# A change to a kernel

A Trainium2 kernel in raw Bass. Each change is traced through the code before it is run; then its result is given, and at the end why.

## The inputs

The reference program's inputs, by name, type and shape:

~~~text
L0_attn_hidden_states: float32 [8, 256, 512]
L0_attn_qkv_w: float32 [12288, 512]
L0_attn_out_w: float32 [512, 4096]
L0_attn_gate_w: float32 [4096, 512]
L0_attn_norm_w: float32 [4096]
L0_ffn_router_w: float32 [512, 16]
L0_ffn_router_b: float32 [16]
L0_ffn_router_bias: float32 [16]
L0_ffn_ew1: float32 [16, 512, 128]
L0_ffn_eb1: float32 [16, 128]
L0_ffn_ew2: float32 [16, 512, 128]
L0_ffn_eb2: float32 [16, 128]
L0_ffn_ew3: float32 [16, 128, 512]
L0_ffn_eb3: float32 [16, 512]
L0_ffn_sw1: float32 [512, 256]
L0_ffn_sb1: float32 [256]
L0_ffn_sw2: float32 [512, 256]
L0_ffn_sb2: float32 [256]
L0_ffn_sw3: float32 [256, 512]
L0_ffn_sb3: float32 [512]
L1_attn_Wqkv: float32 [512, 384]
L1_attn_bqkv: float32 [384]
L1_attn_Wo: float32 [128, 512]
L1_attn_bo: float32 [512]
L1_ffn_A: float32 [64, 16, 512]
L1_ffn_B: float32 [64, 512, 16]
L1_ffn_Wr: float32 [64, 512]
~~~

## The kernel

This version passes the check below. Parts that the changes do not touch are left out, as marked.

~~~python
import math
from contextlib import ExitStack
import numpy as np
import concourse.bass as bass
from concourse import mybir
F32 = mybir.dt.float32
F32R = mybir.dt.float32r
I32 = mybir.dt.int32
ALU = mybir.AluOpType
ACT = mybir.ActivationFunctionType
AX_X = mybir.AxisListType.X
P = 128
B, S, D = 8, 256, 512
T = B * S
NT = T // P
KC = D // P
GT = 512
NG = T // GT
TPG = GT // P
EPS = 1e-5
H, DH = 32, 128
# ... lines 22 to 38 left out
CHOSEN = 2
# ... lines 40 to 72 left out
        ins = pe.matmul(out, wl, mh, start=False, stop=stop and i == n - 1, skip_group_check=True)
# ... lines 74 to 86 left out
        slot_of = top.enter_context(nc.sbuf_tensor("slot_of", [P, CHOSEN, NT], I32))
# ... lines 88 to 101 left out
class Routing:
# ... lines 103 to 105 left out
        self.lg, self.sc, self.m0, self.m1 = (
            work[:, i * n:(i + 1) * n].rearrange("p (t e) -> p t e", e=E) for i in range(4))
# ... lines 108 to 123 left out
        first = self.weight[:, 0:n].unsqueeze(1).to_broadcast(full)
# ... lines 125 to 129 left out
    def scores(self, v):
        over_e = [P, NT, E]
        self.chain = c = Chain(v, self.v_side)
        v.wait_ge(self.dma_side, 32)
        c.link(v.tensor_tensor(self.lg, self.logits, self.b.unsqueeze(1).to_broadcast(over_e), ALU.add))
        c.link(v.tensor_reduce(self.red, self.lg, AX_X, ALU.max))
        v.tensor_tensor(self.lg, self.lg, self.red.unsqueeze(2).to_broadcast(over_e),
                        ALU.subtract).then_inc(self.v_shift, 1)
        c.link(v.tensor_scalar(self.weight, self.consts[:, C_TILE:C_TILE + E], -1.0, float(E), ALU.mult, ALU.add))
# ... lines 139 to 200 left out
    def place(self, v, slot_of, ready):
# ... lines 202 to 248 left out
ORDER = (1, 5, 6, 2, 7, 3, 4)
WBLK = 2 * P
WSEC = 7 * WBLK
RAW = 2 * SEC
HT = T // 2
HTILES = HT // P
UNITS = NP_
TOTAL = {"pe_p": 456, "pe_s": 128, "pe_av": 64, "pe_out": 136, "pe_sums": 1, "a_c": 388, "a_sq": 64,
         "a_yh": 68, "a_root2": 1, "w_hi": 294, "w_lo": 294, "v_c": 128, "v_mask": 128, "v_y": 64, "v_yl": 68, "v_acc": 128,
# ... lines 258 to 273 stand in the diff
    def __init__(self, kind, m=0):
        self.kind, self.m = kind, m
        self.front, self.first, self.second, self.even, self.odd, self.end = (
            kind.startswith(k) for k in ("front", "first", "second", "even", "odd", "end"))
# ... lines 278 to 280 left out
        self.takes = self.since(0, 22, 44, 30, 48)
# ... lines 282 to 296 left out
    def split(self, what):
        return self.splits + self.SPLIT[self.kind][what]
    def summed(self, what):
        return self.sums + self.SUMMED[self.kind][what]
# ... lines 301 to 304 left out
    def place(self, what):
        return self.PLACE[self.kind][what]
# ... lines 307 to 311 left out
        return 1 if self.front else 2 if self.first or what in ("g", "v") else 3
    def section(self, j):
        return j + (1 if self.odd else 0)
FRONT = [Round(f"front{h}") for h in range(2)]
FIRST, SECOND, END = (Round(k) for k in ("first", "second", "end"))
def zero(n):
    return isinstance(n, int) and n == 0
def attention(nc, ctx, x_tiles, xn_dram, x1_dram, token_slots, w_pairs, o_pairs, decay, norm_w, router_w,
# ... lines 320 to 322 left out
    def sb(name, shape, dt=F32):
        return ctx.enter_context(nc.sbuf_tensor(name, shape, dt))
    def sem(name):
        return ctx.enter_context(nc.semaphore(name))
# ... lines 327 to 345 left out
    qT = sb("qT", [P, 2, HT])
    kt_at = nc.sbuf_base
    kT = sb("kT", [P, 2, HT])
    gT = sb("gT", [P, 2, HT])
    vt_at = nc.sbuf_base
    vt = sb("vt", [P, HTILES, 2 * DH])
    vt_odd = [nc.alloc_sbuf_tensor_at(f"vt_odd{g}", [P, TPG, 2 * DH], F32, offset=at + 4 * 2 * GT)
# ... lines 353 to 355 left out
    ms2 = sb("ms2", [P, 2, P])
    msh = sb("msh", [P, 2, S], F32R)
    dcur = sb("dcur", [P, 2, S])
    q_lo, k_lo = (nc.alloc_sbuf_tensor_at(n, [P, 2, HT], F32R, offset=at) for n, at in (("q_lo", qt_at), ("k_lo", kt_at)))
    v_lo = nc.alloc_sbuf_tensor_at("v_lo", [P, HTILES, 2 * DH], F32R, offset=vt_at)
    v_odd_lo = [nc.alloc_sbuf_tensor_at(f"v_odd_lo{g}", [P, TPG, 2 * DH], F32R, offset=at + 4 * 2 * GT)
# ... lines 362 to 366 left out
    t5 = sb("t5", [P, GT])
# ... lines 368 to 430 left out
        def low(self, v, n):
            i, k = self.item(n)
            v.wait_ge(x_a_xh, 16 * self.m + n + 1)
            v.tensor_tensor(xl(i)[:, k, :], self.bank(n)[:], xh[:, i, k, :].bitcast(F32), ALU.subtract).then_inc(x_v_xl, 1)
# ... lines 435 to 467 left out
        def statistics(self, v, tiles, first=0, arrived=None):
# ... lines 469 to 502 left out
    with ExitStack() as inner:
        ps = [inner.enter_context(nc.psum_tensor(f"bank{i}", [P, GT], F32)) for i in range(8)]
        pj, sc, ot, op = ps[0:3], ps[3:5], ps[5], ps[6:8]
# ... lines 506 to 521 left out
        pe_p, pe_s, pe_av, pe_out, pe_sums = (sem(n) for n in ("pe_p", "pe_s", "pe_av", "pe_out", "pe_sums"))
        a_c, a_sq, a_yh, a_root2, w_hi = (sem(n) for n in ("a_c", "a_sq", "a_yh", "a_root2", "w_hi"))
        a_s, v_s = sem("a_s"), sem("v_s")
        v_c, v_mask, v_y, v_yl, v_acc, v_sh, v_var2, v_fin, v_chain, v_nw = (
            sem(n) for n in ("v_c", "v_mask", "v_y", "v_yl", "v_acc", "v_sh", "v_var2", "v_fin", "v_chain",
                             "v_nw"))
# ... lines 528 to 633 left out
        def half(h):
            last = h == 1
            def wait(eng, sem_, n):
                eng.wait_ge(sem_, n + h * TOTAL.get(sem_.name, 0))
            if last:
                router = Routing(logits, rrows, consts, far[:, 4 * D:8 * D], small, sem)
                v_masks, pe_pre, v_slots, v_gates = (sem(n) for n in ("v_masks", "pe_pre", "v_slots", "v_gates"))
# ... lines 641 to 663 left out
            V_ORDER = (0, 3, 2, 1)
# ... lines 665 to 672 left out
            def taken_n(r, what, j):
                if r.end:
                    return r.takes + ("ab", "t5", "a", "c").index(what) + 4 * j + 1
                if what == "v":
                    if r.first and j in early:
                        return (6 if last else 0) + j + 1
                    return r.takes + 19 + (j if r.first else V_ORDER.index(j))
                return r.takes + j * 6 + ("ab", "t5", "a", "e", "c", "b").index(what) + 1 + ahead(r, j)
# ... lines 681 to 691 left out
            def sync(sp):
                lead, rest = experts["sync"](sp) if last else (None, None)
                def run(r):
# ... lines 695 to 727 left out
                    if not r.first:
                        wait(sp, v_mask, 8 * n)
                        sp.dma_start(dcur[:], decay[n][:, :, 0:S]).then_inc(dma_d, 16)
# ... lines 731 to 738 left out
                    if r.even:
# ... lines 740 to 745 stand in the diff
                        wait(sp, dma_o, 16 * UNITS)
                        sp.dma_start(so_in, shared_o).then_inc(dma_o, 16)
                    if r.even:
# ... lines 749 to 784 left out
            def tensor(pe):
# ... lines 786 to 841 left out
                def project_v(r, i):
# ... lines 843 to 851 left out
                    elif i == 3:
                        wait(pe, a_c, taken_n(r, "v", 1))
                    for s in range(2):
# ... lines 855 to 857 left out
                        for k in range(KC):
                            b = (k // 2) * 2 + t // TPG
                            c = slice(3 * WSEC + k * 2 * P, 3 * WSEC + (k + 1) * 2 * P)
                            parts.append((xh[:, b, k % 2, tok], xl(b)[:, k % 2, tok], wh[:, c], wl[:, c]))
# ... lines 862 to 878 stand in the diff
                        ins = three_passes(pe, sc[0][:, i * S:(i + 1) * S],
                                           [(kh[:, i, :], k_lo[:, hd, s0:s0 + P], qh[:, i, :], q_lo[:, hd, s0:s0 + S])],
                                           i == 0, True)
# ... lines 882 to 894 stand in the diff
                        else:
                            low, v1 = v_lo[:, 2 * b, c], vt[:, 2 * b + 1, c]
                        three_passes(pe, out, [(vh[:, i, :], low, msh[:, i, :], ms_lo[:, i, :])], True, False)
                        ins = pe.matmul(out[:, P:S], v1, ms2[:, i, :], start=False, stop=True, skip_group_check=True)
                    ins.then_inc(pe_av, 1)
                def project_out(r, t):
# ... lines 901 to 921 left out
                def section(r, j, *ks):
                    for k in ks:
                        product(r, j, k)
                def run(r):
                    if r.first:
# ... lines 927 to 943 left out
                        section(r, 0, 6)
                        blocks[h].by_token(pe, ot)
                        section(r, 0, *ORDER[3:])
                        if last:
# ... lines 948 to 954 stand in the diff
                            wait(pe, v_masks, 1)
# ... lines 956 to 992 stand in the diff
                        if r.end:
                            for t in range(TPG, HTILES):
                                if not last:
                                    for i in ((0, 1, 2, 3), (4, 5), (6, 7), ())[t - TPG]:
                                        if i % 4 == 0:
                                            wait(pe, dma_rows[i // 4], 16 * TPG)
                                        if i in (2, 3):
                                            wait(pe, a_c, taken_n(END, "ac"[i - 2], 1))
# ... lines 1001 to 1028 stand in the diff
                    ins = pe.matmul(ot[:, t:t + 1], sqacc[:, t * P:(t + 1) * P], ones, start=True, stop=True)
                ins.then_inc(pe_sums, 1)
# ... lines 1031 to 1034 left out
                def shared_out(t):
                    if t == 0:
                        wait(pe, w_lo, END.split("so"))
# ... lines 1038 to 1073 left out
            def scalar(a):
                lead, rest = experts["scalar"](a) if last else (None, None)
                def dest(j, what):
                    if j >= 3:
                        to = {"a": vt[:, 0:TPG, :], "c": vt[:, TPG:HTILES, :], "b": vt_odd[0], "e": vt_odd[1]}[what]
                        return to[:, 2 * (j - 3):2 * (j - 2), :].rearrange("p t c -> p (t c)")
                    hd = j
                    first, second = (gT[:, 0, :], gT[:, 1, :]) if j == 2 else (qT[:, hd, :], kT[:, hd, :])
                    return {"a": first[:, 0:GT], "c": first[:, GT:HT], "b": second[:, 0:GT], "e": second[:, GT:HT]}[what]
                def take(r, j, what):
                    if what == "ab":
# ... lines 1085 to 1091 left out
                        elif not r.end:
                            wait(a, a_c, taken_n(r, "b", j - 1))
                        if j and r.end:
                            wait(a, v_sh, 2)
                        a.copy(pj[1][:], pj[0][:]).then_inc(a_c, 1)
                        return
                    if what == "t5":
                        wait(a, pe_p, product_n(r, j, 5))
                        if j:
                            wait(a, a_c, taken_n(r, "c", j - 1))
                        elif not r.first:
                            wait(a, a_c, r.takes)
                        if j and r.end:
# ... lines 1105 to 1114 stand in the diff
                    if r.end:
                        a.activation(ysc[j]["ac".index(what)], src[:], ACT.Silu, bias=sbias[:, j:j + 1]).then_inc(a_c, 1)
                    else:
                        a.activation(dest(j, what), src[:], ACT.Tanh if j == 2 else ACT.Silu,
                                     scale=0.5 if j == 2 else 1.0).then_inc(a_c, 1)
                def take_v(r, i):
                    wait(a, pe_p, values_n(r, i))
                    if r.second and i != V_ORDER[3]:
                        wait(a, pe_p, values_n(r, V_ORDER[2]))
                    to = (vt_odd[i // 2], 2 * i % TPG) if r.second else (vt, 2 * i)
                    a.activation(to[0][:, to[1]:to[1] + 2, :].rearrange("p t c -> p (t c)"), pj[(0, 2, 1, 2)[i]][:],
                                 ACT.Silu).then_inc(a_c, 1)
                def square(u, g):
                    wait(a, v_y, 4 * u + g + 1)
                    wait(a, p_sq, 4 * u + g + 1)
                    a.activation(sq[:], ot[:], ACT.Square).then_inc(a_sq, 1)
                def y_high(u, g):
                    if g == 2:
                        wait(a, pe_out, 8 * u + TPG)
                    a.activation(yh[g % 2][:], yf[:], ACT.Identity, scale=nwcur[:, g % 2:g % 2 + 1]).then_inc(a_yh, 1)
                def split(r, what, *pieces):
                    for i in pieces:
                        cols = piece(r.place(what), i)
                        if i == 0 and what == "v":
                            wait(a, dma_w[3], 16 * r.arrived(what))
                        elif i == 0:
                            wait(a, p_comb, r.summed(what))
                        a.copy(wh[:, cols], w_in[:, cols]).then_inc(w_hi, 1)
                def split_o(n, i):
                    if i == 0:
                        wait(a, dma_o, n * 16 + 16)
# ... lines 1146 to 1167 stand in the diff
                    wait(a, v_mask, u * 8 + (2 * g + 2))
                    a.copy(msh[:], ms[:]).then_inc(a_s, 1)
                def gates_high(g):
                    if g == 0:
                        wait(a, pe_s, 8 * UNITS)
                    a.wait_ge(pe_gt, g + 1)
                    a.copy(gate_t[:, g * GT:(g + 1) * GT], sc[g % 2][0:GROWS, :]).then_inc(a_gt, 1)
                def run(r):
                    u = r.u
                    if r.first:
                        if not last:
# ... lines 1179 to 1189 left out
                            for i in range(12, 16):
                                blocks[0].high(a, i)
# ... lines 1192 to 1204 stand in the diff
                        blocks[h].take_route(a, 1, sc[1])
                        if not last:
                            for norm in later:
                                norm.roots(a)
# ... lines 1209 to 1278 stand in the diff
                        gates_high(2)
                        gates_high(3)
                        return
                    if r.end:
                        wait(a, pe_p, product_n(r, 1, 4))
                        for i in range(2):
                            split_o(UNITS, i)
                        return
# ... lines 1287 to 1316 stand in the diff
                        split(r, "k", 0, 1)
# ... lines 1318 to 1332 stand in the diff
                            take(r, j, "b")
                            split(r, what, 3)
# ... lines 1335 to 1363 left out
                for what in "qk":
                    for i in range(4):
                        cols = piece(FRONT[1].place(what), i)
                        if i == 0:
                            a.wait_ge(p_comb, TOTAL["p_comb"] + FRONT[1].summed(what))
                        a.copy(wh[:, cols], w_in[:, cols]).then_inc(w_hi, 1)
# ... lines 1370 to 1407 stand in the diff
                        wait(v, pe_p, product_n(r, j, 6))
                        wait(v, a_c, taken_n(r, "t5", j))
                        v.tensor_tensor(pj[2][:], pj[1][:], t5[:], ALU.add).then_inc(v_c, 1)
                    else:
                        wait(v, pe_p, product_n(r, j, 7))
                        v.tensor_tensor(t5[:], pj[1][:], t5[:], ALU.add).then_inc(v_c, 1)
# ... lines 1414 to 1422 left out
                def y_low(u, g):
                    wait(v, a_yh, 4 * u + g + 1)
                    v.scalar_tensor_tensor(yl[g % 2][:], yf[:], nwcur[:, g % 2:g % 2 + 1], yh[g % 2][:].bitcast(F32),
                                           ALU.mult, ALU.subtract).then_inc(v_yl, 1)
# ... lines 1427 to 1432 left out
                def add_out(u, t):
                    wait(v, pe_out, 8 * u + t + 1)
                    if zero(u):
                        if t == 0 and not last:
                            v.wait_ge(dma_xn, 16 * NT)
                        if t == 2 and last:
                            v.wait_ge(v_gates, 1)
                        v.tensor_copy(now[:, t, :], op[t % 2][:]).then_inc(v_acc, 1)
                        return
                    v.tensor_tensor(now[:, t, :], op[t % 2][:], now[:, t, :], ALU.add).then_inc(v_acc, 1)
                def gates_low(g):
                    v.wait_ge(a_gt, g + 1)
                    low = gate_t[32:64, g * GT:(g + 1) * GT]
# ... lines 1446 to 1456 left out
                def mean_square():
                    wait(v, pe_sums, 1)
                    v.tensor_scalar(mean, ot[:, 0:HTILES], 1.0 / (H * DH), EPS, ALU.mult, ALU.add).then_inc(v_var2, 1)
                def low_shared(g, i):
                    wait(v, a_yh, 4 * UNITS + 2 * g + i + 1)
# ... lines 1462 to 1467 stand in the diff
                        if not last:
# ... lines 1469 to 1483 left out
                        summed(r, 1, "e")
                        if last:
                            router.masks(v, v_masks)
# ... lines 1487 to 1547 stand in the diff
                            gates_low(3)
                        if end:
# ... lines 1550 to 1554 left out
                            for t in range(TPG, HTILES):
# ... lines 1556 to 1560 left out
                                add_out(u, t)
                                if t == TPG + 1 and not last:
# ... lines 1563 to 1584 stand in the diff
                        for i in range(2):
# ... lines 1586 to 1592 left out
                def finish(t):
                    wait(v, v_acc, 8 * UNITS - HTILES + t + 1)
                    wait(v, pe_out, 8 * UNITS + (2 * t + 1 if last else t + 1))
# ... lines 1596 to 1629 left out
            def gpsimd(pool):
                def add(r, what, half=h):
                    place = r.place(what)
                    pool.wait_ge(dma_w[place], (r.arrived(what) * 16) + half * TOTAL[f"dma_w{place}"])
                    add_up(pool, place, p_comb, r.summed(what) - 4 + half * TOTAL["p_comb"])
                def low(r, what, half=h):
                    pieces = 2 if what == "v" else 4
                    for i in range(pieces):
                        pool.wait_ge(w_hi, r.split(what) + (half * TOTAL["w_hi"] - pieces + i + 1))
                        cols = piece(r.place(what), i)
                        pool.tensor_tensor(wl[:, cols], w_in[:, cols], wh[:, cols].bitcast(F32), ALU.subtract).then_inc(
                            w_lo, 1)
                def add_low(r, what, half=h):
                    add(r, what, half)
                    low(r, what, half)
                def low_o(r, what="o"):
                    high, out, src = (soh, sol, so_in) if what == "so" else (oh, ol, o_in)
                    for i in range(2):
                        c = slice(i * GT, (i + 1) * GT)
                        wait(pool, w_hi, r.split(what) + (i - 1))
                        pool.tensor_tensor(out[:, c], src[:, c], high[:, c].bitcast(F32), ALU.subtract).then_inc(w_lo, 1)
                def add_squares(u, g):
                    wait(pool, a_sq, 4 * u + g + 1)
                    wait(pool, p_sq, 4 * u + g + 1)
                    c = slice((g // 2) * GT, (g // 2 + 1) * GT)
                    pool.tensor_tensor(sqacc[:, c], sqacc[:, c], sq[:], ALU.add).then_inc(p_sq, 1)
                def run(r):
# ... lines 1657 to 1692 left out
                    sends = last and not r.second
                    if sends:
                        pick(u, 0 if r.last() else n)
# ... lines 1696 to 1718 stand in the diff
                        low(r, "v1")
                    else:
                        low(r, "q")
# ... lines 1722 to 1727 left out
                    if r.second and last:
                        pool.wait_ge(v_slots, 1)
# ... lines 1730 to 1799 left out
    end = at
# ... lines 1801 to 1828 left out
    pe_xt, pe_h, pe_o, a_hi, a_hi3, a_xh, a_s, a_hh, a_y, v_lo, v_xl, v_hf, v_hl, v_y, p_lo3, p_cur, p_clear = (
        sem(n) for n in ("pe_xt", "pe_h", "pe_o", "a_hi", "a_hi3", "a_xh", "a_s", "a_hh", "a_y", "v_lo", "v_xl",
                         "v_hf", "v_hl", "v_y", "p_lo3", "p_cur", "p_clear"))
# ... lines 1832 to 1848 left out
    def wait(eng, sem_, n):
        if not isinstance(n, int) or n > 0:
            eng.wait_ge(sem_, n)
# ... lines 1852 to 2044 left out
    end = at
# ... lines 2046 to 2068 left out
    vt = sb("l1_v", [P, TPG, DH])
# ... lines 2070 to 2130 left out
    for what, g, i in events:
        if what in ("qkv", "part", "hid"):
# ... lines 2133 to 2135 left out
        if what not in ("qkv", "part", "hid") and what not in quiet:
# ... lines 2137 to 2162 left out
        for what, g, i in events:
# ... lines 2164 to 2261 left out
        for what, g, i in events:
# ... lines 2263 to 2323 left out
        for what, g, i in events:
# ... lines 2325 to 2557 left out
~~~

## The check

Each version is built for the chip and then run in the instruction-level simulator with its race detector on. The run must end, and the outputs must be finite and agree with the reference within bounds. A version can fail by a data race, a semaphore race, a deadlock, NaN or inf, wrong values, a read of memory that it has not written, or a refusal by the build. The simulator fills memory that was never written with NaN and refuses most reads of bytes that still belong to an earlier tile.

## Change 1, to the kernel above

~~~diff
--- before.py
+++ after.py
@@ -258,16 +258,17 @@
          "v_sh": 4, "a_s": 256, "v_s": 256, "v_var2": 1, "v_fin": 8, "x_fin": 8, "v_nw": 16, "p_comb": 256, "p_sq": 65,
          "dma_w0": 16 * 24, "dma_w1": 16 * 17, "dma_w2": 16 * 16, "dma_w3": 16 * 23, "dma_o": 16 * 17, "dma_d": 256,
          "dma_again0": 64, "dma_again1": 64}
-ITEMS = ((0, 0), (0, 1), (1, 0), (1, 1), (0, 2), (0, 3), (1, 2), (1, 3))
+GROUP_OF = ((0, 0), (1, 0), (0, 2), (1, 2))
+PIECE_N, SCORE_N = (1, 2, 5, 7), (3, 4, 6, 8)
 class Round:
     SPLIT = {"front0": {"v": 2, "q": 6, "k": 10, "g": 14}, "front1": {"q": 4, "k": 8, "v": 10, "g": 14},
              "first": {"q": 4, "k": 8}, "second": {"o": 2, "g": 6, "v": 8, "q": 12, "k": 16},
-             "even": {"g": 4, "o": 6, "v0": 10, "v1": 14, "q": 18, "k": 22}, "odd": {"o": 2, "g": 6, "q": 10, "k": 14},
+             "even": {"o": 2, "g": 6, "v0": 10, "v1": 14, "q": 18, "k": 22}, "odd": {"o": 2, "g": 6, "q": 10, "k": 14},
              "end": {"o": 2, "so": 4}}
     SUMMED = {"front0": {"q": 4, "k": 8, "g": 12}, "front1": {"q": 4, "k": 8, "g": 12}, "first": {"q": 4, "k": 8},
               "second": {"g": 4, "q": 8, "k": 12}, "even": {"g": 4, "v0": 8, "v1": 12, "q": 16, "k": 20},
               "odd": {"g": 4, "q": 8, "k": 12}}
-    READY = {"second": (-4, 0, 6, 8), "even": (-4, 0, 4, 14), "odd": (-4, 0, 6), "end": (-4, 0)}
+    READY = {"second": (-4, 0, 6, 8), "even": (-4, 0, 6, 14), "odd": (-4, 0, 6), "end": (-4, 0)}
     PLACE = {"front0": {"q": 0, "k": 1, "g": 2, "v": 3}, "front1": {"q": 0, "k": 1, "g": 2, "v": 3},
              "first": {"q": 0, "k": 1}, "second": {"g": 2, "v": 3, "q": 0, "k": 1},
              "even": {"g": 2, "v0": 3, "v1": 0, "q": 1, "k": 2}, "odd": {"g": 3, "q": 0, "k": 1}}
@@ -740,6 +741,8 @@
                         bring(sp, r, "k", pair_section(n + 1, 1))
                     elif not r.last():
                         bring(sp, SECOND if r.first else Round("even", r.m + 1), "g", pair_section(n + 1, 2))
+                    if not r.first:
+                        wait(sp, pe_out, 8 * r.u + 8)
                     sp.dma_start(o_in[:], o_pairs[n]).then_inc(dma_o, 16)
                     if r.last():
                         wait(sp, w_lo, END.splits)
@@ -862,17 +865,17 @@
                         ins = three_passes(pe, pj[bank][:, s * 2 * P:(s + 1) * 2 * P], parts, s == 0, True)
                     ins.then_inc(pe_p, 1)
                 def pieces(u, g, r=None):
-                    hd, b = ITEMS[2 * g]
+                    hd, b = GROUP_OF[g]
                     if r:
-                        wait(pe, a_c, taken_n(r, "b", 0))
-                    if r is None or not r.first:
-                        wait(pe, v_mask, u * 8 + (2 * g - 1))
+                        wait(pe, a_c, taken_n(r, "b", 1))
+                    if g >= 2:
+                        wait(pe, v_mask, u * 8 + (2 * g - 3))
                     for i in range(2):
-                        c = slice((b + i) * S + P, (b + i + 1) * S)
-                        ins = pe.matmul(sc[1][:, i * P:(i + 1) * P], kT[:, hd, c], qT[:, hd, c], start=True, stop=True)
+                        c, to = slice((b + i) * S + P, (b + i + 1) * S), (g % 2) * 2 + i
+                        ins = pe.matmul(sc[1][:, to * P:(to + 1) * P], kT[:, hd, c], qT[:, hd, c], start=True, stop=True)
                     ins.then_inc(pe_s, 1)
                 def scores(u, g):
-                    hd, b = ITEMS[2 * g]
+                    hd, b = GROUP_OF[g]
                     wait(pe, v_s, u * 16 + (4 * g + 2))
                     for i in range(2):
                         s0 = (b + i) * S
@@ -882,13 +885,11 @@
                     ins.then_inc(pe_s, 1)
                 def values(r, g):
                     u = r.u
-                    if g == 0:
-                        wait(pe, a_c, r.takes)
-                    else:
+                    if g or not zero(u):
                         wait(pe, a_sq, 4 * u + g)
                     wait(pe, v_s, u * 16 + (4 * g + 4))
                     for i in range(2):
-                        hd, b = ITEMS[2 * g + i]
+                        hd, b = GROUP_OF[g][0], GROUP_OF[g][1] + i
                         c, out = slice(hd * DH, (hd + 1) * DH), ot[:, (b % 2) * S:(b % 2 + 1) * S]
                         if r.even or r.end:
                             low, v1 = v_odd_lo[b // 2][:, 2 * (b % 2), c], vt_odd[b // 2][:, 2 * (b % 2) + 1, c]
@@ -948,7 +949,6 @@
                             project_v(r, 0)
                             project_v(r, 1)
                         section(r, 1, *ORDER)
-                        pieces(0, 0, r)
                         section(r, 2, *ORDER[:4])
                         if last:
                             masks = router.lg.rearrange("p t e -> p (t e)")
@@ -956,37 +956,38 @@
                             pe.matmul(ot[:, 0:NT * E], consts[:, C_TRI:C_TRI + P], masks, start=True, stop=True)
                             pe.matmul(op[0][:, 0:NT * E], consts[:, C_ONES:C_ONES + P], masks, start=True,
                                       stop=True).then_inc(pe_pre, 1)
+                        pieces(0, 0, r)
+                        pieces(0, 1)
                         section(r, 2, *ORDER[4:])
                     else:
                         section(r, 0, 1)
-                        pieces(r.u, 1)
-                        section(r, 0, 5)
                         values(r, 0)
                         scores(r.u, 1)
-                        section(r, 0, 6)
+                        section(r, 0, 5)
                         pieces(r.u, 2)
-                        section(r, 0, 2, 7)
+                        section(r, 0, 6, 2, 7, 3)
                         values(r, 1)
                         scores(r.u, 2)
-                        section(r, 0, 3)
-                        pieces(r.u, 3)
                         section(r, 0, 4)
                         section(r, 1, 1)
-                        values(r, 2)
-                        scores(r.u, 3)
+                        pieces(r.u, 3)
                         section(r, 1, 5)
                         project_out(r, 0)
                         section(r, 1, 6)
+                        values(r, 2)
+                        scores(r.u, 3)
                         project_out(r, 1)
+                        section(r, 1, 2)
                         project_out(r, 2)
-                        section(r, 1, 2)
+                        section(r, 1, 7)
                         project_out(r, 3)
                         if r.end and last:
                             gates_by_feature(0)
                             gates_by_feature(1)
-                        section(r, 1, 7)
-                        values(r, 3)
-                        section(r, 1, 3, 4)
+                        section(r, 1, 3)
+                        if r.end:
+                            values(r, 3)
+                        section(r, 1, 4)
                         if r.end and last:
                             gates_by_feature(2)
                             gates_by_feature(3)
@@ -1001,28 +1002,32 @@
                                         refill.transpose(pe, i)
                                 project_out(r, t)
                             return
+                        section(r, 2, 1)
+                        values(r, 3)
                         pieces(r.n, 0, r)
-                        section(r, 2, 1, 5)
-                        for t, k in zip(range(TPG, HTILES), (6, 2, 7, 3)):
-                            project_out(r, t)
-                            section(r, 2, k)
+                        pieces(r.n, 1)
+                        section(r, 2, 5, 6)
+                        scores(r.n, 0)
+                        section(r, 2, 2, 7)
+                        project_out(r, 4)
+                        section(r, 2, 3)
+                        project_out(r, 5)
                         section(r, 2, 4)
+                        project_out(r, 6)
+                        project_out(r, 7)
                     if r.first and last:
                         scores(0, 0)
                         project_v(r, 2)
                         project_v(r, 3)
                         return
                     if r.second:
-                        for i in V_ORDER[:3]:
+                        for i in V_ORDER:
                             project_v(r, i)
                     if r.even:
                         section(r, 3, *ORDER)
-                        section(r, 4, 1, 5)
-                    scores(r.n, 0)
-                    if r.second:
-                        project_v(r, V_ORDER[3])
-                    if r.even:
-                        section(r, 4, *ORDER[2:])
+                        section(r, 4, *ORDER)
+                    if r.first:
+                        scores(0, 0)
                 all_rounds(pe, run)
                 wait(pe, p_sq, 4 * UNITS + 1)
                 for t in range(HTILES):
@@ -1105,10 +1110,10 @@
                             wait(a, v_sh, 1)
                         a.copy(t5[:], pj[2][:]).then_inc(a_c, 1)
                         return
+                    if what in "ec" and j == 0 and not r.first and not r.end:
+                        wait(a, pe_s, r.u * 8 + SCORE_N[2])
                     if what == "e":
                         wait(a, v_c, summed_n(r, j, "e"))
-                        if j == 0 and not r.first:
-                            wait(a, pe_s, r.u * 8 + 6)
                     else:
                         wait(a, pe_p, product_n(r, j, {"a": 2, "c": 3, "b": 4}[what]))
                     src = {"a": pj[0], "c": pj[2], "b": pj[1], "e": t5}[what]
@@ -1146,22 +1151,23 @@
                     high, raw = (soh, so_in) if isinstance(n, int) and n == UNITS else (oh, o_in)
                     a.copy(high[:, i * D:(i + 1) * D], raw[:, i * D:(i + 1) * D]).then_inc(w_hi, 1)
                 def high_kq(u, g, r=None):
-                    hd, b = ITEMS[2 * g]
+                    hd, b = GROUP_OF[g]
                     if r:
-                        wait(a, a_c, taken_n(r, "b", 0))
-                    if last or g or not zero(u):
-                        wait(a, pe_s, u * 8 + 2 * g)
+                        wait(a, a_c, taken_n(r, "b", g))
+                    if g:
+                        wait(a, pe_s, u * 8 + SCORE_N[g - 1])
+                    elif last or not zero(u):
+                        wait(a, pe_s, u * 8)
                     both = [x[:, hd, b * S:(b + 2) * S].rearrange("p (i c) -> p i c", i=2) for x in (kT, qT)]
                     a.copy(kh[:], both[0][:, :, 0:P]).then_inc(a_s, 1)
                     a.copy(qh[:], both[1]).then_inc(a_s, 1)
-                def high_v(r, g):
-                    u = r.u
-                    hd, b = ITEMS[2 * g]
-                    if g == 0:
-                        wait(a, a_c, r.takes)
+                def high_v(u, g, odd, taken=None):
+                    hd, b = GROUP_OF[g]
+                    if taken is not None:
+                        wait(a, a_c, taken)
                     if last or g or not zero(u):
                         wait(a, pe_av, 4 * u + g)
-                    v = vt_odd[b // 2][:] if r.even or r.end else vt[:, 2 * b:2 * b + 4, :]
+                    v = vt_odd[b // 2][:] if odd else vt[:, 2 * b:2 * b + 4, :]
                     v = v.rearrange("p (i k) c -> p i k c", k=2)[:, :, 0, hd * DH:(hd + 1) * DH]
                     a.copy(vh[:], v).then_inc(a_s, 1)
                 def high_ms(u, g):
@@ -1192,13 +1198,10 @@
                             a.wait_ge(dma_xn, 16 * HTILES)
                         else:
                             split(FRONT[h], "v", 0, 1)
-                    if not r.first:
-                        high_v(r, 0)
-                        high_ms(u, 0)
-                        high_kq(u, 1)
+                    odd = r.even or r.end
                     take(r, 0, "ab")
-                    take(r, 0, "t5")
                     if r.first:
+                        take(r, 0, "t5")
                         blocks[h].take_route(a, 0, sc[0])
                         if not last:
                             split(FRONT[h], "g", 0, 1, 2, 3)
@@ -1209,70 +1212,68 @@
                     else:
                         square(u, 0)
                         y_high(u, 0)
-                        high_v(r, 1)
+                        take(r, 0, "t5")
                         high_ms(u, 1)
+                        high_v(u, 1, odd, r.takes)
                         high_kq(u, 2)
+                        split_o(u, 0)
+                        split_o(u, 1)
                     if r.even:
                         split(r, "g", 0, 1)
                     take(r, 0, "a")
                     if r.even:
                         split(r, "g", 2, 3)
+                    if not r.first:
+                        square(u, 1)
                     if not r.end:
                         take(r, 0, "e")
                     if r.end and last:
                         a.wait_ge(dma_b3, 48)
                         a.copy(b3s, b3_raw).then_inc(a_b3, 1)
+                    take(r, 0, "c")
                     if not r.first:
-                        square(u, 1)
                         y_high(u, 1)
-                        high_v(r, 2)
                         high_ms(u, 2)
-                        high_kq(u, 3)
-                    take(r, 0, "c")
+                        high_v(u, 2, odd)
                     if not r.end:
                         take(r, 0, "b")
-                    if not r.first:
-                        split_o(u, 0)
-                        split_o(u, 1)
                     if r.first and last:
                         router.exponentials(a)
                         take_v(r, 0)
                         take_v(r, 1)
-                    if r.second:
-                        split(r, "g", 0, 1)
                     take(r, 1, "ab")
-                    if r.second:
-                        split(r, "g", 2, 3)
-                    elif r.odd:
-                        split(r, "g", 0, 1)
-                    elif r.even:
-                        split(r, "v0", 0, 1)
                     if r.end and last:
                         split_o(UNITS, 0)
                         split_o(UNITS, 1)
-                    if not r.first:
-                        square(u, 2)
-                        high_v(r, 3)
-                        high_ms(u, 3)
                     take(r, 1, "t5")
                     if r.first and last:
                         split(FRONT[h], "g", 0, 1, 2, 3)
-                    elif r.second:
+                    if not r.first:
+                        high_kq(u, 3)
+                    if r.second or r.odd:
+                        split(r, "g", 0, 1)
+                    if not r.first:
+                        square(u, 2)
+                        high_ms(u, 3)
+                        high_v(u, 3, odd)
+                    if r.second or r.odd:
+                        split(r, "g", 2, 3)
+                    if r.second:
                         split(r, "v", 0, 1)
-                    elif r.odd:
-                        split(r, "g", 2, 3)
-                    elif r.even:
+                    if r.even:
+                        split(r, "v0", 0, 1)
+                    take(r, 1, "a")
+                    if r.even:
                         split(r, "v0", 2, 3)
-                    take(r, 1, "a")
+                    if not r.end:
+                        take(r, 1, "e")
                     if not r.first:
                         y_high(u, 2)
-                    if not r.end:
-                        take(r, 1, "e")
                     if r.end and last:
                         gates_high(0)
                         gates_high(1)
                     take(r, 1, "c")
-                    if not r.first:
+                    if r.end:
                         square(u, 3)
                         y_high(u, 3)
                     if r.end and last:
@@ -1287,30 +1288,41 @@
                     take(r, 1, "b")
                     high_kq(r.n, 0, r)
                     if r.second or r.odd:
-                        split(r, "q", 0, 1)
+                        split(r, "q", 0)
                     take(r, 2, "ab")
+                    if not r.first:
+                        square(u, 3)
+                        y_high(u, 3)
                     if r.first:
                         split(r, "q", 0, 1)
                     elif r.even:
                         split(r, "v1", 0)
                     else:
-                        split(r, "q", 2)
+                        split(r, "q", 1)
                     take(r, 2, "t5")
                     if r.first:
                         split(r, "q", 2, 3)
                     elif r.even:
-                        split(r, "v1", 1, 2, 3)
+                        split(r, "v1", 1, 2)
                     else:
-                        split(r, "q", 3)
-                        split(r, "k", 0, 1)
+                        split(r, "q", 2, 3)
                     if r.first and last:
                         wait(a, x_fin, 0)
                     take(r, 2, "a")
+                    if not r.first:
+                        high_ms(r.n, 0)
+                    if r.odd:
+                        high_v(r.n, 0, True, r.takes)
+                        high_kq(r.n, 1)
+                    take(r, 2, "e")
+                    take(r, 2, "c")
+                    if r.second or r.odd:
+                        split(r, "k", 0, 1)
+                    if r.even:
+                        split(r, "v1", 3)
+                    take(r, 2, "b")
                     if r.second or r.odd:
                         split(r, "k", 2, 3)
-                    take(r, 2, "e")
-                    take(r, 2, "c")
-                    take(r, 2, "b")
                     if r.first:
                         if last:
                             take_v(r, 2)
@@ -1318,15 +1330,23 @@
                         if last:
                             take_v(r, 3)
                         split(r, "k", 2, 3)
+                        high_ms(0, 0)
+                        high_v(0, 0, False, taken_n(r, "v", 3))
+                        high_kq(0, 1)
                     if r.second:
                         for i in V_ORDER:
                             take_v(r, i)
+                        high_v(1, 0, True, taken_n(r, "v", V_ORDER[3]))
+                        high_kq(1, 1)
                     if r.even:
                         for j, what in ((3, "q"), (4, "k")):
                             take(r, j, "ab")
                             take(r, j, "t5")
                             split(r, what, 0)
                             take(r, j, "a")
+                            if j == 4:
+                                high_v(r.n, 0, False, taken_n(r, "a", 4))
+                                high_kq(r.n, 1)
                             split(r, what, 1, 2)
                             take(r, j, "e")
                             take(r, j, "c")
@@ -1370,38 +1390,39 @@
             def vector(v):
                 (lead_rows, lead_weights), rest = experts["vector"](v) if last else ((None, None), None)
                 def mask_pieces(u, g):
-                    wait(v, pe_s, u * 8 + (2 * g + 1))
+                    wait(v, pe_s, u * 8 + PIECE_N[g])
                     if g == 0:
                         wait(v, dma_d, 16 * u + 16)
                     if last or g or not zero(u):
                         wait(v, pe_av, 4 * u + g)
-                    v.tensor_tensor(ms2[:], sc[1][:, 0:2 * P].rearrange("p (i c) -> p i c", i=2),
-                                    dcur[:, ITEMS[2 * g][0], 0:P].unsqueeze(1).to_broadcast([P, 2, P]),
+                    at = (g % 2) * 2 * P
+                    v.tensor_tensor(ms2[:], sc[1][:, at:at + 2 * P].rearrange("p (i c) -> p i c", i=2),
+                                    dcur[:, GROUP_OF[g][0], 0:P].unsqueeze(1).to_broadcast([P, 2, P]),
                                     ALU.mult).then_inc(v_mask, 1)
                 def mask(u, g):
-                    wait(v, pe_s, u * 8 + (2 * g + 2))
+                    wait(v, pe_s, u * 8 + SCORE_N[g])
                     v.tensor_tensor(ms[:], sc[0][:].rearrange("p (i c) -> p i c", i=2),
-                                    dcur[:, ITEMS[2 * g][0], :].unsqueeze(1).to_broadcast([P, 2, S]),
+                                    dcur[:, GROUP_OF[g][0], :].unsqueeze(1).to_broadcast([P, 2, S]),
                                     ALU.mult).then_inc(v_mask, 1)
                 def low_kq(u, g):
-                    hd, b = ITEMS[2 * g]
+                    hd, b = GROUP_OF[g]
                     raw, low = ([x[:, hd, b * S:(b + 2) * S].rearrange("p (i c) -> p i c", i=2) for x in both]
                                 for both in ((kT, qT), (k_lo, q_lo)))
                     wait(v, a_s, u * 16 + (4 * g + 1))
                     v.tensor_tensor(low[0][:, :, 0:P], raw[0][:, :, 0:P], kh[:].bitcast(F32), ALU.subtract).then_inc(v_s, 1)
                     wait(v, a_s, u * 16 + (4 * g + 2))
-                    wait(v, pe_s, u * 8 + (2 * g + 1))
+                    wait(v, pe_s, u * 8 + PIECE_N[g])
                     v.tensor_tensor(low[1], raw[1], qh[:].bitcast(F32), ALU.subtract).then_inc(v_s, 1)
-                def low_v(r, g):
-                    hd, b = ITEMS[2 * g]
-                    raw, low = (vt_odd[b // 2][:], v_odd_lo[b // 2][:]) if r.even or r.end else (
+                def low_v(u, g, odd):
+                    hd, b = GROUP_OF[g]
+                    raw, low = (vt_odd[b // 2][:], v_odd_lo[b // 2][:]) if odd else (
                         x[:, 2 * b:2 * b + 4, :] for x in (vt, v_lo))
                     raw, low = (x.rearrange("p (i k) c -> p i k c", k=2)[:, :, 0, hd * DH:(hd + 1) * DH]
                                 for x in (raw, low))
-                    wait(v, a_s, r.u * 16 + (4 * g + 3))
+                    wait(v, a_s, u * 16 + (4 * g + 4))
                     v.tensor_tensor(low, raw, vh[:].bitcast(F32), ALU.subtract).then_inc(v_s, 1)
                 def low_ms(u, g):
-                    wait(v, a_s, u * 16 + (4 * g + 4))
+                    wait(v, a_s, u * 16 + (4 * g + 3))
                     v.tensor_tensor(ms_lo[:], ms[:], msh[:].bitcast(F32), ALU.subtract).then_inc(v_s, 1)
                 def summed(r, j, what):
                     if what == "c":
@@ -1462,6 +1483,7 @@
                     v.tensor_tensor(ysl[g][i], ysc[i][g], ysh[g][i].bitcast(F32), ALU.subtract).then_inc(v_yl, 1)
                 def run(r):
                     n, u, first, second, end = r.n, r.u, r.first, r.second, r.end
+                    odd = r.even or end
                     if first:
                         norm_weights(0)
                         tiles = [[now[:, g * TPG + t, :] for t in range(TPG)] for g in range(2)]
@@ -1487,61 +1509,66 @@
                         else:
                             later[1].scale(v, tiles[1])
                             v.wait_ge(ln_xn, 4)
+                        summed(r, 2, "c")
                         low_kq(0, 0)
-                        summed(r, 2, "c")
                         summed(r, 2, "e")
                         if last:
                             wait(v, pe_pre, 1)
                             router.count(v, ot[:, 0:NT * E], op[0][:, 0:NT * E])
+                        mask_pieces(0, 0)
+                        mask(0, 0)
+                        low_ms(0, 0)
+                        low_v(0, 0, False)
+                        low_kq(0, 1)
                     else:
-                        low_v(r, 0)
-                        low_ms(u, 0)
-                        low_kq(u, 1)
                         gated(u, 0)
                         mask_pieces(u, 1)
                         mask(u, 1)
+                        y_low(u, 0)
+                        low_ms(u, 1)
                         summed(r, 0, "c")
-                        y_low(u, 0)
-                        low_v(r, 1)
-                        low_ms(u, 1)
+                        low_v(u, 1, odd)
                         low_kq(u, 2)
                         summed(r, 0, "e")
                         gated(u, 1)
                         mask_pieces(u, 2)
                         mask(u, 2)
-                        y_low(u, 1)
-                        low_v(r, 2)
-                        low_ms(u, 2)
-                        low_kq(u, 3)
-                        if second and last:
-                            router.place(v, slot_of, v_slots)
                         if end:
                             shared_product(0, 1)
                             shared_product(0, 0)
+                        y_low(u, 1)
+                        low_ms(u, 2)
+                        low_v(u, 2, odd)
+                        if second and last:
+                            router.place(v, slot_of, v_slots)
+                        add_out(u, 0)
+                        low_kq(u, 3)
+                        summed(r, 1, "c")
                         gated(u, 2)
                         mask_pieces(u, 3)
                         mask(u, 3)
-                        low_v(r, 3)
                         low_ms(u, 3)
+                        low_v(u, 3, odd)
                         if end and last:
                             v.wait_ge(a_b3, 1)
                             v.tensor_tensor(b3s[64:GROWS, :], b3_raw[64:GROWS, :], b3s[64:GROWS, :].bitcast(F32),
                                             ALU.subtract).then_inc(v_b3, 1)
                         if second and last:
                             router.gates_of_choices(v, gate_of)
-                        add_out(u, 0)
-                        summed(r, 1, "c")
                         add_out(u, 1)
                         if second and last:
                             router.experts_of_tiles(v, expert_of, gates, v_gates)
                         add_out(u, 2)
+                        summed(r, 1, "e")
                         add_out(u, 3)
                         y_low(u, 2)
-                        summed(r, 1, "e")
                         if end and last:
                             gates_low(0)
                             gates_low(1)
                         gated(u, 3)
+                        if not end:
+                            low_kq(n, 0)
+                            mask_pieces(n, 0)
                         y_low(u, 3)
                         if end and last:
                             gates_low(2)
@@ -1563,22 +1590,26 @@
                                     low_shared(0, 0)
                                     low_shared(0, 1)
                             return
-                        low_kq(n, 0)
                         norm_weights(n)
-                        add_out(u, 4)
                         summed(r, 2, "c")
-                        add_out(u, 5)
-                        add_out(u, 6)
+                        mask(n, 0)
                         summed(r, 2, "e")
-                        add_out(u, 7)
+                        low_ms(n, 0)
+                        if r.odd:
+                            low_v(n, 0, True)
+                            low_kq(n, 1)
+                        for t in range(TPG, HTILES):
+                            add_out(u, t)
+                    if second:
+                        low_v(1, 0, True)
+                        low_kq(1, 1)
                     if r.even:
                         summed(r, 3, "c")
                         summed(r, 3, "e")
-                    mask_pieces(n, 0)
-                    mask(n, 0)
-                    if r.even:
                         summed(r, 4, "c")
                         summed(r, 4, "e")
+                        low_v(n, 0, False)
+                        low_kq(n, 1)
                 all_rounds(v, run)
                 if last:
                     for g in range(2):
@@ -1696,23 +1727,21 @@
                     add_squares(u, 0)
                     if sends:
                         send(0)
-                    if r.even:
-                        add_low(r, "g")
-                        add_squares(u, 1)
-                        low_o(r)
-                    else:
-                        add_squares(u, 1)
-                        low_o(r)
-                        add_low(r, "g")
+                    low_o(r)
+                    add(r, "g")
+                    add_squares(u, 1)
+                    low(r, "g")
                     if r.second:
                         low(r, "v")
                     if r.even:
-                        add_low(r, "v0")
+                        add(r, "v0")
                     if sends:
                         pool.wait_ge(ids_out, u * 32 + 16)
                     add_squares(u, 2)
                     if sends:
                         send(1)
+                    if r.even:
+                        low(r, "v0")
                     add(r, "v1" if r.even else "q")
                     add_squares(u, 3)
                     if r.even:
~~~

### Trace

1. Hunks in order.
   - `ITEMS` becomes `GROUP_OF`, with `PIECE_N`, `SCORE_N`; `SPLIT` and `READY` of "even" change.
   - SP: `wait(sp, pe_out, 8 * r.u + 8)` before the `o_in` DMA.
   - PE: `pieces` alternates halves of bank `sc[1]`; waits in `pieces` and `values` change; `run` is reordered.
   - ACT: the `take` "e"/"c" wait, `high_kq`, `high_v`, and the order of `high_ms`/`high_v` (`a_s`, `kh`, `qh`, `vh`, `msh`).
   - DVE: `mask_pieces` reads one half of `sc[1]`; `low_*` counts and order (`v_s`, `v_mask`).
   - Pool: `low_o` moves before "g"; `low(r, "v0")` moves after `add_squares(u, 2)`.

2. Index map. The old `ITEMS[2*g]` gives (0,0), (1,0), (0,2), (1,2), and `GROUP_OF` gives the same. The second item was b+1 of the same head, which `GROUP_OF[g][1] + i` reproduces. Equal.

3. `pe_s` count. PE issues pieces 0, 1, scores 0, then in the next round scores 1, pieces 2, scores 2, pieces 3, scores 3. The values are 1, 2, 3, 4, 5, 6, 7, 8. `PIECE_N` = 1, 2, 5, 7 and `SCORE_N` = 3, 4, 6, 8 agree for unit 0, a middle unit and the last.

4. `a_s` count. ACT issues kq0 (1, 2), ms0 (3), v0 (4), kq1 (5, 6), ms1 (7), v1 (8), kq2, ms2, v2, kq3, ms3 (15), v3 (16). `low_ms` waits for 4g+3 and `low_v` for 4g+4; DVE follows the same order, so `values` at 4g+4 holds. In the even round ms0 precedes v0, which sits after `take(4, "a")`. Consistent.

5. Can `high_ms(u, g)` overwrite `msh` while values g-1 reads it, now that it precedes `high_v`? It waits for `v_mask` 8u+2g+2. That increment comes from `mask`, behind `mask_pieces` on DVE, which waited for `pe_av` 4u+g. Closed by that chain.

6. Can takes destroy old operands? `take(0, "a")` writes qT head 0, first half. ACT passed `high_kq(u, 2)`, which waited for scores 1 (count 4), later than scores 0. "e" and "c" wait for count 6, scores 2. Head 1, second half, follows `high_ms(u, 3)`, hence scores 3. For gT "e", `square(u, 3)` has waited for `gated(u, 3)`. All ordered.

7. Does `high_kq(n, 1)` without `r` read an unfinished kT? `take(2, "ab")` reaches the printed wait on `taken_n(r, "b", j - 1)`, j = 2, so head 1's "b" has completed. `high_v(n, 0, True, r.takes)` in odd rounds needs values taken in the earlier round, covered by `r.takes`. In second and even rounds later `taken_n` counts are given. `values` drops its `a_c` wait, but `v_s` 4 follows that chain.

8. Weight counts. Even: ACT now issues `split_o` (2), then g (6), v0 (10), v1 (14), q (18), k (22), matching `SPLIT`. Pool follows the same order: `low_o`, g, v0. `READY` 6 for the g section agrees.

9. Deadlock, mid-round. PE: section (0,1), values 0, scores 1 (needs `low_kq(u, 1)`, issued in the previous round), pieces 2 (`v_mask` 8u+1, already there), values 1, scores 2. ACT has high_ms1, high_v1 and high_kq2 ready after `take(0, "t5")`, whose product 5 precedes. Then project_out 0 needs `y_low(u, 1)`, which precedes `add_out(u, 0)`. DVE's `low_kq(u, 3)` needs pieces 3, issued earlier. ACT's `y_high(u, 2)` waits for four outputs; project_out 3 needs only `add_out(u, 1)`. No cycle there.

10. Round tail. Values 3 follows section (2,1), so `take(2, "ab")` can pass and `square(u, 3)` then waits for `gated(u, 3)`. DVE's `low_kq(n, 0)` and `mask_pieces(n, 0)` wait for pieces n,0, issued after values 3. project_out 6 waits for `add_out(u, 4)`, which needs product 7 and not product 4. The new SP wait holds only later DMAs; the even k load is issued before it. The loads ahead of `dcur` are left out, so nothing more is claimed there. Printed order closes.

11. Now bank `sc[1]`, a [P, 512] fp32 tensor, 2048 bytes per partition and exactly one bank. Group 0 writes columns 0–255, group 1 columns 256–511. Is anything placed between the two? PE issues `pieces(r.n, 0, r)` and `pieces(r.n, 1)` adjacently. For g = 1, neither `if r` nor `if g >= 2` fires, so it has no wait. DVE's `mask_pieces(n, 0)` waits for `pe_s` 8n+1, the completion of group 0 alone, and reads columns 0–255.

12. Does any other DVE wait hold this read behind group 1? `low_kq(n, 0)` waits for `a_s` counts 1 and 2 and `pe_s` 8n+1; `high_kq(n, 0, r)` waits for 8u+8 = 8n. The mask also waits for `dma_d` and `pe_av` 4n. None implies `pe_s` 8n+2. Conversely group 1 does not wait for `v_mask` 8n+1. In round 0 the same holds.

13. The overlap recurs. Pieces 2 waits for `v_mask` 8u+1 and writes columns 0–255, while `mask_pieces(u, 1)`, allowed at `pe_s` 8u+2, may be reading columns 256–511. Pieces 3 waits for `v_mask` 8u+3, and `mask_pieces(u, 2)` may be reading. The removed wait, `2 * g - 1`, held each group behind the previous group's read.

14. Do disjoint columns suffice? The Trainium skill's PSUM page says collisions go by bank and 32-partition quadrant, and that a TensorE write with a VectorE read of disjoint columns of one bank raises an error. Both accesses span all 128 partitions. It asks for guards by bank, not by address. The half-bank split leaves this pair unguarded.

15. Weighing. Counts, operand lifetimes and the printed wait graph close. What remains is the unordered PE write and DVE read in bank `sc[1]`, first at pieces (0,1) against `mask_pieces(0, 0)`, then every unit. No finite-value or hang fault was found ahead of it. A bank-conflict finding is the forecast; the doubt is whether the checker judges by bank or by bytes, since the bytes are disjoint.

Verdict before the run: it fails with a data race (chance of passing: 35 in 100).

### Result

The version failed with a data race.

~~~text
PsumBankConflict: PSUM bank conflict (core 0): DVE READ(bank4) and the earlier PE WRITE(bank4) both use PSUM bank 4, partitions 0-31, and nothing orders them: the earlier instruction is PE instruction #356 and engine DVE is only synchronized with PE instructions through #342.
Prior Instruction I-1457 :  PE Matmult out=[dt.float32@bank4_set+128:[[512, 128], [1, 128]]] in=[dt.float32@qT_set+896:[[2048, 128], [1, 128]], dt.float32@kT_set+896:[[2048, 128], [1, 128]]] start_tensor_calc=True stop_tensor_calc=True tile_size=(128, 128) tile_position=(0, 0)  update:S[pe_s]++1
Current Instruction I-11435 : DVE TensorTensor wait:S[pe_av]>=1 out=[dt.float32@ms2_set:[[256, 128], [1, 256]]] in=[dt.float32@bank4_set+256:[[512, 128], [1, 256]], dt.float32@dcur_set+256:[[512, 128], [0, 2], [1, 128]]] op=AluOpType.mult  update:S[v_mask]++1
~~~

## Trying a fix

Step 13 found it: `bank4_set+128` with `qT_set+896` is the last matmul of `pieces(0, 2)`; `bank4_set+256` with `pe_av>=1` is `mask_pieces(0, 1)`. Pieces 2 and 3 must wait for the preceding group's read; `mask_pieces(n, 0)` must wait for group 1's write.

~~~diff
--- before.py
+++ after.py
@@ -260,5 +260,5 @@
          "dma_again0": 64, "dma_again1": 64}
 GROUP_OF = ((0, 0), (1, 0), (0, 2), (1, 2))
-PIECE_N, SCORE_N = (1, 2, 5, 7), (3, 4, 6, 8)
+PIECE_N, SCORE_N = (2, 2, 5, 7), (3, 4, 6, 8)
 class Round:
     SPLIT = {"front0": {"v": 2, "q": 6, "k": 10, "g": 14}, "front1": {"q": 4, "k": 8, "v": 10, "g": 14},
@@ -870,5 +870,5 @@
                         wait(pe, a_c, taken_n(r, "b", 1))
                     if g >= 2:
-                        wait(pe, v_mask, u * 8 + (2 * g - 3))
+                        wait(pe, v_mask, u * 8 + (2 * g - 1))
                     for i in range(2):
                         c, to = slice((b + i) * S + P, (b + i + 1) * S), (g % 2) * 2 + i
~~~

Pieces 2 and 3 now wait for `v_mask` 8u+3 and 8u+5, the reads of groups 1 and 2. Group 0's read waits for `pe_s` 8n+2, issued adjacently without a wait. Values 3 already puts the next unit's pieces behind `mask_pieces(u, 3)`. The needed values and scores precede the stricter waits on PE, so no cycle shows in the printed order. The left-out waits in `gated`, and a second hidden fault, remain the risks. Chance of passing: 80 in 100.

The patched version passed the check.

The pass confirms both hunks together: the reported pair is ordered and no other fault shows. The patched version was not run on a chip. The patch cures the fault, giving up the overlap of pieces 2 and 3 with the preceding group's read. For n = 0 the `PIECE_N` hunk adds no needed order to `mask_pieces(n, 0)`, which already followed `pieces(0, 1)` through product 7. `PIECE_N` also delays `low_kq(n, 0)`, more than its operands need. Neither hunk was tested alone.

## Why change 1 failed

The deciding rule is in the message and in the Trainium skill's PSUM page: order by bank and 32-partition quadrant. That page has a TensorE write with a VectorE read at disjoint columns raise `PSUM_COLLISION` and spoil the read, so a chip would be harmed if they overlap.

Before the change `u * 8 + (2 * g - 1)` held groups 1 to 3 behind the preceding group's read.

The trace in hindsight. The forecast was right. Steps 13 and 14 decided it; step 13 names the reported pair.

Step 12, "In round 0 the same holds", is false. There `summed(r, 2, "e")`, which waits for product 7, precedes `mask_pieces(0, 0)`, and PE issues product 7 after `pieces(0, 1)`; matmuls complete in order. For n >= 1 the step stands.

Step 15, "first at pieces (0,1) against `mask_pieces(0, 0)`", is false: first is `pieces(0, 2)` against `mask_pieces(0, 1)`.

Steps 7, 9 and 10 rest partly on left-out waits in `take` and `project_out`. The result settles that the checker judges by bank, not bytes. The patched version has both pairs ordered.

To carry over. When a change removes or relaxes a wait between two engines that use one PSUM bank, disjoint columns do not make it safe: check each engine pair by bank and quadrant, in both directions, and recount the waits separately for the first round.
